# A change to a kernel

A Trainium2 kernel in raw Bass. Each change is traced through the code before it is run; then its result is given, and at the end why.

## The inputs

The reference program's inputs, by name, type and shape:

~~~text
x: float32 [4, 256, 256]
ctx_768: float32 [4, 4096, 192]
L0_xattn_Wq: float32 [256, 1024]
L0_xattn_Wk: float32 [192, 1024]
L0_xattn_Wv: float32 [192, 1024]
L0_xattn_Wo: float32 [1024, 256]
L0_xattn_bo: float32 [256]
L0_attn_q_w: float32 [256, 256]
L0_attn_k_w: float32 [256, 256]
L0_attn_v_w: float32 [256, 256]
L0_attn_Wq: float32 [16, 16, 16]
L0_attn_Wk: float32 [16, 16, 16]
L0_attn_g_w: float32 [256, 256]
L0_attn_g_b: float32 [256]
L0_attn_base_decay_logits: float32 [16, 16]
L0_attn_out_w: float32 [256, 256]
L0_attn_out_b: float32 [256]
L0_attn_ln_g: float32 [256]
L0_attn_ln_b: float32 [256]
L0_ffn_gate_w: float32 [8, 256]
L0_ffn_w1: float32 [8, 256, 256]
L0_ffn_b1: float32 [8, 256]
L0_ffn_w2: float32 [8, 256, 256]
L0_ffn_b2: float32 [8, 256]
L0_ffn_w3: float32 [8, 256, 256]
L0_ffn_b3: float32 [8, 256]
L0_ffn_sw1: float32 [512, 256]
L0_ffn_sw2: float32 [512, 256]
L0_ffn_sw3: float32 [256, 512]
~~~

## The kernel

This version passes the check below. Parts that the changes do not touch are left out, as marked.

~~~python
import concourse.bass as bass
from concourse import mybir
from contextlib import ExitStack
F32 = mybir.dt.float32
F32R = mybir.dt.float32r
ALU = mybir.AluOpType
ACT = mybir.ActivationFunctionType
AX = mybir.AxisListType
P = 128
DM = 256
ROWS = 256
RT = ROWS // P
KEYS = 4096
CTX = 192
HEADS = 16
DH = 64
CH = 512
NC = KEYS // CH
KT = CH // P
QH = 4
NG = HEADS // QH
EPS = 1e-5
MROW = 64
M2 = 96
def cross_attention(nc, nb, top, d):
    ctx = ExitStack()
    with ctx:
        def sb(name, shape, dt=F32):
            return ctx.enter_context(nc.sbuf_tensor(name, shape, dt))
        def sem(name):
            return ctx.enter_context(nc.semaphore(name))
        x1, ident, ones = top["x1"], top["ident"], top["ones"]
        NR = nb * RT
        C = sb("C", [P, 3, KEYS], F32R)
        craw = sb("craw", [P, 2, CH])
        KH = sb("KH", [P, 2, NC, CH], F32R)
        KL = sb("KL", [P, 2, NC, CH], F32R)
        V = sb("V", [P, NC * KT, QH * DH])
        PR = sb("PR", [P, 2, KT * ROWS])
# ... lines 40 to 44 left out
        Q1 = sb("Q1", [P, 2, 2, ROWS], F32R)
        Q2 = sb("Q2", [P, 2, 2, ROWS], F32R)
# ... lines 47 to 49 left out
        nmx = sb("nmx", [P, 2, RT])
# ... lines 51 to 65 left out
        ps = ctx.enter_context(nc.psum_tensor("ps1", [P, 8, 512], F32))
        psS, psK, psA, psO, psV, psM = ps[:, 0:2, :], ps[:, 2, :], ps[:, 3:5, :], ps[:, 5, :], ps[:, 6, :], ps[:, 7, :]
        x_in, c_in, wraw_in = sem("x_in"), sem("c_in"), sem("wraw_in")
        whi, wlo, wst, xst, xn_in = sem("whi"), sem("wlo"), sem("wst"), sem("xst"), sem("xn_in")
# ... lines 70 to 73 left out
        wq_in = [sem(f"wq_in{i}") for i in range(2)]
        wo_in = [sem(f"wo_in{i}") for i in range(2)]
        wv_in = sem("wv_in")
        k_ps, k_hi, k_lo = sem("k_ps"), sem("k_hi"), sem("k_lo")
        a_ps, a_max = sem("a_ps"), sem("a_max")
        s_ps, p_ready, pv_done = sem("s_ps"), sem("p_ready"), sem("pv_done")
        acc_done, fold_done = sem("acc_done"), sem("fold_done")
        o_sb = sem("o_sb")
        l_ps, rl_ready, out_ps, x_added = sem("l_ps"), sem("rl_ready"), sem("out_ps"), sem("x_added")
        q_ps, q_sb, q_hi, q_ready = sem("q_ps"), sem("q_sb"), sem("q_hi"), sem("q_ready")
        m_ready, m_ps, m_row = sem("m_ready"), sem("m_ps"), sem("m_row")
        v_ps, v_sb = sem("v_ps"), sem("v_sb")
        ln = norm_sems(sem, "n1")
        HS = 2 * 2 * NC
        V_JOB = {}
# ... lines 89 to 91 left out
        V_FIRST = sum(late for _, late in V_JOB.values())
        def loops(eng, quad):
            with eng.Fori(0, nb) as b:
                with eng.Fori(0, NG - 1) as g:
                    quad(b * NG + g, b, g, False)
                quad(b * NG + (NG - 1), b, NG - 1, True)
        block = ctx.enter_context(nc.Block())
        @block.sync
        def _(sp):
            def load_ctx(b, c, buf):
                sp.dma_start(crawb[buf], d["ctx"][bass.ds(b, 1), c].rearrange("o p t n -> p (o t) n")).then_inc(craw_in[buf], 16)
            def load_wk(p, slot):
                sp.dma_start(wk[:, slot, :, :].bitcast(F32), d["wk_split"][bass.ds(p, 1)].rearrange("o p t m -> p (o t) m")).then_inc(wk_in[slot], 16)
            def load_wq(p, slot):
                sp.dma_start(wq[:, slot, :, :], d["wq"][bass.ds(p, 1)].rearrange("o p t m -> p (o t) m")).then_inc(wq_in[slot], 16)
            def load_wo(p, slot):
                sp.dma_start(wo[:, slot, :, :], d["wo"][bass.ds(p, 1)].rearrange("o p h m -> p (o h) m")).then_inc(wo_in[slot], 16)
            def load_wv(g):
                sp.dma_start(wv[:].bitcast(F32), d["wv_split"][bass.ds(g, 1)].rearrange("o p t m -> p (o t) m")).then_inc(wv_in, 16)
            def load_xnT(b):
                sp.dma_start(xnT[:], d["xnT"][bass.ds(b, 1)].rearrange("o p t n -> p (o t) n")).then_inc(xn_in, 16)
            sp.dma_start(xin, d["x"]).then_inc(x_in, 16)
            sp.dma_start(rawk, d["wk"]).then_inc(wraw_in, 16)
            load_ctx(0, 0, 0)
            load_ctx(0, 1, 1)
            sp.dma_start(ident[:], d["ident"]).then_inc(c_in, 16)
            sp.dma_start(bo[:], d["bo"]).then_inc(c_in, 16)
            for p in range(2):
# ... lines 120 to 133 left out
            for b in range(nb):
                sp.dma_start(d["xnT"][b], xnT_all[:, :, b * ROWS:b * ROWS + ROWS]).then_inc(xst, 16)
            sp.wait_ge(xst, 16 * nb)
            load_xnT(0)
            load_wo(NC - 1, 1)
            load_wo(0, 0)
            for c in range(2, NC):
                sp.wait_ge(cready, c - 1)
                load_ctx(0, c, c % 2)
            def quad(it, b, g, last):
                for pi in range(2):
                    p = it * 2 + pi
                    of_next = lambda k: (g * 2 + pi + k) % (HEADS // 2)
                    sp.wait_ge(k_ps, NC * p + NC)
                    load_wk(of_next(2), pi)
                    sp.wait_ge(q_ps, p + 1)
                    load_wq(of_next(2), pi)
                    if pi == 1:
                        sp.wait_ge(v_ps, it * 16 + 16)
                        load_wv((g + 1) % NG)
                    if last and pi == 0:
                        sp.wait_ge(q_ps, p + 2)
                        load_xnT((b + 1) % nb)
                        for c in range(NC):
                            sp.wait_ge(cready, b * NC + NC + c)
                            load_ctx((b + 1) % nb, c, 0)
                    sp.wait_ge(out_ps, 2 * p + 3)
                    load_wo(of_next(1), (pi + 1) % 2)
            loops(sp, quad)
        @block.tensor
        def _(pe):
            bank = lambda r: ps[:, r % 4, :]
            pe.wait_ge(c_in, 32)
            transpose_rows(pe, ln, NR, lambda r: x1[:, RT + r, :], bank, ident)
            pe.wait_ge(ln["t_sb"], NR)
            def split_product(out, stationary, moving):
                for i, (w, c) in enumerate([(0, 0), (0, 1), (2, 0), (1, 2), (3, 2)]):
                    mm = pe.matmul(out, stationary(w, c), moving(w, c), start=(i == 0), stop=(i == 4))
                return mm
            def project_q(slot):
                for t in range(2):
                    mm = pe.matmul(psM[:, 0:ROWS], wq[:, slot, t, :], xnT[:, t, :], start=(t == 0), stop=(t == 1))
                mm.then_inc(q_ps, 1)
            def project_k(slot, c):
                split_product(psK, lambda w, _: wk[:, slot, w, :], lambda _, k: C[:, k, c * CH:c * CH + CH]).then_inc(k_ps, 1)
            def guess(slot, h, c):
                for t in range(RT):
                    pe.matmul(psA[:, t, :], Q1[:, slot, h, t * P:t * P + P], KH[:, h, c, :],
                              start=True, stop=True).then_inc(a_ps, 1)
            def project_v(u):
                for k in range(2):
                    t = 2 * u + k
                    mm = split_product(psV[:, k * 256:k * 256 + 256], lambda _, c: C[:, c, t * P:t * P + P],
                                       lambda w, _: wv[:, w, :])
                mm.then_inc(v_ps, 1)
            def scores(slot, h, c):
                for k in range(KT):
                    out = psS[:, k // 2, (k % 2) * ROWS:(k % 2) * ROWS + ROWS]
                    pe.matmul(out, KH[:, h, c, k * P:k * P + P], Q1[:, slot, h, :], start=True, stop=False)
                    mm = pe.matmul(out, KL[0:M2, h, c, k * P:k * P + P], Q2[0:M2, slot, h, :], start=False, stop=True)
                mm.then_inc(s_ps, 1)
            def weighted_sum(hd, h, c):
                for k in range(KT):
                    half = k % 2
                    mm = pe.matmul(psO[half * DH:half * DH + DH, h * ROWS:h * ROWS + ROWS], V[:, c * KT + k, hd * DH:hd * DH + DH],
                                   PR[:, h, k * ROWS:k * ROWS + ROWS],
                                   start=(c == 0 and k < 2 and h == 0), stop=(c == NC - 1 and k >= 2), skip_group_check=True)
                mm.then_inc(pv_done, 1)
            def row_sums():
                for h in range(2):
                    for t in range(RT):
                        mm = pe.matmul(psM[:, 2 * h + t:2 * h + t + 1], accf[:, h, t * P:t * P + P], ones[:, 0:1], start=True, stop=True)
                mm.then_inc(l_ps, 1)
            def project_out(slot, h):
                for t in range(RT):
                    mm = pe.matmul(psM[:, t * DM:t * DM + DM], Ot[:, h, t * P:t * P + P], wo[:, slot, h, :], start=True, stop=True)
                mm.then_inc(out_ps, 1)
            def max_row(h):
                for t in range(RT):
                    mm = pe.matmul(psM[MROW:MROW + 1, h * ROWS + t * P:h * ROWS + t * P + P], nmx[:, h, t:t + 1], ident[:, :],
                                   start=True, stop=True)
                mm.then_inc(m_ps, 1)
            pe.wait_ge(xn_in, 16)
            pe.wait_ge(wq_in[0], 16)
            project_q(0)
            pe.wait_ge(wk_in[0], 16)
            for c in range(NC):
                pe.wait_ge(cready, c + 1)
                if c > 0:
                    pe.wait_ge(k_lo, 2 * c)
                    pe.wait_ge(k_hi, 4 * c)
                project_k(0, c)
                for u in range(2 * c, min(2 * c + 2, V_FIRST)):
                    if u == 0:
                        pe.wait_ge(wv_in, 16)
                        pe.wait_ge(wlo, 2)
                    else:
                        pe.wait_ge(v_sb, u)
                    project_v(u)
                if c > 0:
                    if c == 1:
                        pe.wait_ge(q_ready, 1)
                    for h in range(2):
                        pe.wait_ge(k_hi, 4 * (c - 1) + 2 * h + 2)
                        if 2 * (c - 1) + h > 0:
                            pe.wait_ge(a_max, 4 * (c - 1) + 2 * h)
                        guess(0, h, c - 1)
            pe.wait_ge(init, 5)
            pe.sem_inc(pv_done, 1)
            pe.sem_inc(out_ps, 1)
            pe.sem_inc(m_ps, 1)
            for half in range(2):
                pe.matmul(psO[half * DH:half * DH + DH, :], V[:, 31, DH:2 * DH], PR[:, 1, 0:2 * ROWS],
                          start=True, stop=False, skip_group_check=True)
            def quad(it, b, g, last):
                for t in range(HS):
                    pi, c, h = t // (2 * NC), t % (2 * NC) // 2, t % 2
                    p, T = it * 2 + pi, it * HS + t
                    nslot = (pi + 1) % 2
                    chunk = NC * p + c
                    nchunk = chunk + NC
                    def sum_before():
                        pe.wait_ge(p_ready, T + 1)
                        u = (t - 1) % HS
                        if t > 0 and pi == 0:
                            pe.wait_ge(v_sb, it * 16 + 2 * (u % (2 * NC) // 2) + 2)
                        if t % (2 * NC) == 1:
                            pe.wait_ge(o_sb, p + 1)
                        weighted_sum(u // (2 * NC) * 2 + u % 2, u % 2, u % (2 * NC) // 2)
                    if c == 0 and h == 0:
                        for k in range(2):
                            pe.wait_ge(k_hi, 4 * (NC * p + NC - 1) + 2 * k + 2)
                            pe.wait_ge(a_max, 4 * (NC * p + NC - 1) + 2 * k)
                            guess(pi, k, NC - 1)
                            if k == 0:
                                sum_before()
                        pe.wait_ge(m_ready, 2 * p + 1)
                        pe.wait_ge(x_added, 4 * p + 4)
                        max_row(0)
                    if c == 0:
                        pe.wait_ge(m_row, 2 * p + 1 + h)
                    pe.wait_ge(k_lo, 2 * chunk + h + 1)
                    pe.wait_ge(p_ready, T + 1)
                    scores(pi, h, c)
                    if c == 0 and h == 0:
                        pe.wait_ge(m_ready, 2 * p + 2)
                        max_row(1)
                    if c == 0 and h == 1:
                        pe.wait_ge(wq_in[nslot], (it + 1 + pi) * 16)
                        if last and pi == 1:
                            pe.wait_ge(xn_in, (b + 2) * 16)
                        project_q(nslot)
                    if h == 1:
                        if c > 0:
                            if c == 1:
                                pe.wait_ge(q_ready, p + 2)
                            pe.wait_ge(k_hi, 4 * nchunk)
                            pe.wait_ge(a_max, 4 * (nchunk - 1))
                            guess(nslot, 0, c - 1)
                        if c == 0:
                            pe.wait_ge(wk_in[nslot], (it + 1 + pi) * 16)
                        if last and pi == 1:
                            pe.wait_ge(cready, b * NC + NC + c + 1)
                        pe.wait_ge(k_lo, 2 * nchunk)
                        if c == 0:
                            pe.wait_ge(k_hi, 4 * nchunk)
                        project_k(nslot, c)
                        if c > 0:
                            pe.wait_ge(a_max, 4 * (nchunk - 1) + 2)
                            guess(nslot, 1, c - 1)
                    if not (c == 0 and h == 0):
                        sum_before()
                    if t in V_JOB:
                        u, ahead = V_JOB[t]
                        if u == 0:
                            pe.wait_ge(wv_in, (it + 1) * 16 + 16)
                        pe.wait_ge(v_sb, (it + ahead) * 16 + u)
                        project_v(u)
                    if c == 2 and h == 0:
                        pe.wait_ge(fold_done, 4 * p + 4)
                        pe.wait_ge(q_sb, p + 2)
                        row_sums()
                    if c in (3, 4) and h == 0:
                        pe.wait_ge(rl_ready, p + 1)
                        pe.wait_ge(x_added, 4 * p + 2 * (c - 3) + 4)
                        pe.wait_ge(wo_in[nslot], (it + 1) * 16)
                        project_out(nslot, c - 3)
            loops(pe, quad)
            pairs = nb * HEADS // 2
            pe.wait_ge(p_ready, pairs * 2 * NC + 1)
            weighted_sum(QH - 1, 1, NC - 1)
            pe.wait_ge(fold_done, 4 * pairs + 4)
            pe.wait_ge(q_sb, pairs + 1)
            row_sums()
            pe.wait_ge(rl_ready, pairs + 1)
            pe.wait_ge(wo_in[1], (nb * NG + 1) * 16)
            pe.wait_ge(o_sb, pairs + 1)
            for h in range(2):
                pe.wait_ge(x_added, 4 * pairs + 2 * h + 4)
                project_out(1, h)
        @block.scalar
        def _(act):
            norm_sqrt(act, ln, rs)
            act.wait_ge(wraw_in, 16)
            act.activation(khf[:, 0:2048], rawk, ACT.Copy).then_inc(whi, 1)
            act.dma_start(rawv, d["wv"]).then_inc(wraw_in, 16)
            copy_rows(act, ln, NR, lambda r: ps[:, r % 4, :], xnT_all)
            def context_hi(c, buf):
                act.activation(C[:, 0:3:2, c * CH:c * CH + CH], crawb[buf], ACT.Copy).then_inc(chi, 1)
            def keys_hi(c):
                for h in range(2):
                    for half in range(2):
                        act.activation(KH[half * DH:half * DH + DH, h, c, :], psK[h * DH:h * DH + DH], ACT.Copy).then_inc(k_hi, 1)
            def scale_q():
                act.activation(qs[:], psM[:, 0:ROWS], ACT.Copy, scale=float(DH) ** -0.5).then_inc(q_sb, 1)
            def copy_max(slot, h):
                act.activation(Q2[MROW:MROW + 1, slot, h, :], psM[MROW:MROW + 1, h * ROWS:h * ROWS + ROWS], ACT.Copy).then_inc(m_row, 1)
            for c in range(2):
                act.wait_ge(craw_in[c], 16)
                context_hi(c, c)
            act.wait_ge(wraw_in, 32)
            act.activation(klf[:, 0:2048], rawv, ACT.Copy).then_inc(whi, 1)
            act.wait_ge(q_ps, 1)
            scale_q()
            act.wait_ge(wst, 128)
            for c in range(NC):
# ... lines 360 to 362 left out
                act.wait_ge(k_ps, c + 1)
                keys_hi(c)
            act.wait_ge(init, 5)
            act.sem_inc(p_ready, 1)
            def quad(it, b, g, last):
                for t in range(HS):
                    pi, c, h = t // (2 * NC), t % (2 * NC) // 2, t % 2
                    p, T = it * 2 + pi, it * HS + t
                    if c == 0 and h == 0:
                        act.wait_ge(pv_done, T + 2)
                        act.wait_ge(out_ps, 2 * p + 1)
                        act.activation(flat(Ot[:, :, :]), psO, ACT.Copy).then_inc(o_sb, 1)
                        act.wait_ge(m_ps, 2 * p + 2)
                        copy_max(pi, 0)
                    act.wait_ge(s_ps, T + 1)
                    act.wait_ge(pv_done, T + 1)
                    act.wait_ge(acc_done, T + 1)
                    act.activation(PR[:, h, :], flat(psS), ACT.Exp).then_inc(p_ready, 1)
                    if c == 0 and h == 0:
                        act.wait_ge(m_ps, 2 * p + 3)
                        copy_max(pi, 1)
                    if c == 0 and h == 1:
                        act.wait_ge(q_ps, p + 2)
                        act.wait_ge(q_ready, p + 1)
                        scale_q()
                    if h == 1:
                        act.wait_ge(k_ps, NC * (p + 1) + c + 1)
                        keys_hi(c)
                    if last and 4 <= t < 4 + 2 * NC and h == 0:
                        k = (t - 4) // 2
                        act.wait_ge(craw_in[0], 64 + (b * NC + k + 1) * 16)
                        act.wait_ge(k_ps, NC * (it * 2 + 1) + k + 1)
                        context_hi(k, 0)
            loops(act, quad)
            pairs = nb * HEADS // 2
            act.wait_ge(pv_done, pairs * 2 * NC + 2)
            act.wait_ge(out_ps, 2 * pairs + 1)
            act.activation(flat(Ot[:, :, :]), psO, ACT.Copy).then_inc(o_sb, 1)
        @block.vector
        def _(dve):
            def context_lo(c, buf):
                k = slice(c * CH, c * CH + CH)
                dve.tensor_tensor(C[:, 1, k], crawb[buf][:, 0, :], C[:, 0, k].bitcast(F32), ALU.subtract)
                dve.tensor_tensor(C[DH:, 2, k], crawb[buf][DH:, 1, :], C[DH:, 2, k].bitcast(F32), ALU.subtract).then_inc(cready, 1)
            def keys_lo(c, h):
                dve.tensor_tensor(KL[0:DH, h, c, :], psK[h * DH:h * DH + DH], KH[h * DH:h * DH + DH, h, c, :].bitcast(F32), ALU.subtract).then_inc(k_lo, 1)
            def chunk_max(h, c, t):
                dve.tensor_reduce(amx[:, h, t, c:c + 1], psA[:, t, :], AX.X, ALU.max).then_inc(a_max, 1)
            def negate_max(h):
                dve.tensor_reduce(nmx[:, h, :], amx[:, h, :, :], AX.X, ALU.max, negate=True).then_inc(m_ready, 1)
            def copy_v(u):
                dve.tensor_copy(flat(V[:, 2 * u:2 * u + 2, :]), psV).then_inc(v_sb, 1)
            def split_q(slot, before):
                dve.tensor_copy(qh[:], qs[:]).then_inc(q_hi, 1)
                dve.wait_ge(q_hi, before + 1)
                for h in range(2):
                    own = slice(h * DH, h * DH + DH)
                    dve.tensor_copy(Q1[0:DH, slot, h, :], qh[own, :].bitcast(F32))
                    dve.tensor_copy(Q2[0:DH, slot, h, :], qh[own, :].bitcast(F32))
                    ins = dve.tensor_tensor(Q1[DH:, slot, h, :], qs[own, :], qh[own, :].bitcast(F32), ALU.subtract)
                ins.then_inc(q_ready, 1)
            dve.memset(ones[:], 1.0)
            dve.memset(zero[:], 0.0)
            dve.memset(accf[:, :, :], 1.0)
            dve.memset(Q2[MROW:M2].bitcast(F32), 0.0).then_inc(init, 1)
            dve.wait_ge(x_in, 16)
            norm_vector(dve, ln, NR, lambda r: xin[:, r, :], lambda r: x1[:, RT + r, :], st6, mv, rs)
            dve.wait_ge(whi, 1)
            dve.tensor_tensor(khf[:, 2048:4096], rawk, khf[:, 0:2048].bitcast(F32), ALU.subtract).then_inc(wlo, 1)
# ... lines 432 to 437 left out
            dve.wait_ge(c_in, 32)
            dve.tensor_tensor(x1[:, RT:, :], xin, bo[:, :].unsqueeze(1).to_broadcast([P, NR, DM]), ALU.add).then_inc(init, 1)
            dve.memset(x1[:, 0:RT, :], 0.0)
            dve.wait_ge(init, 2)
            dve.memset(PR[:, 1, :], 0.0).then_inc(init, 1)
            dve.wait_ge(q_sb, 1)
            split_q(0, 0)
            dve.wait_ge(wst, 128)
            dve.memset(KL[MROW:M2].bitcast(F32), 0.0).then_inc(init, 1)
            dve.wait_ge(init, 4)
            dve.memset(KL[MROW:MROW + 1].bitcast(F32), 1.0)
            dve.wait_ge(xst, 16 * nb)
            dve.memset(V[:, 28:32, :], 0.0).then_inc(init, 1)
            for c in range(NC):
# ... lines 452 to 457 left out
                for h in range(2):
                    if c > 0:
                        for t in range(RT):
                            dve.wait_ge(a_ps, 4 * (c - 1) + 2 * h + t + 1)
                            chunk_max(h, c - 1, t)
                    if c < NC - 1:
                        dve.wait_ge(k_hi, 4 * c + 2 * h + 2)
                        keys_lo(c, h)
            def quad(it, b, g, last):
                for t in range(HS):
                    pi, c, h = t // (2 * NC), t % (2 * NC) // 2, t % 2
                    p = it * 2 + pi
                    nchunk = NC * (p + 1) + c
                    if c == 0 and h == 0:
                        for k in range(2):
                            for r in range(RT):
                                dve.wait_ge(a_ps, 4 * (NC * p + NC - 1) + 2 * k + r + 1)
                                chunk_max(k, NC - 1, r)
                            dve.wait_ge(a_max, 4 * (NC * p + NC - 1) + 2 * k + 2)
                            dve.wait_ge(m_ps, 2 * p + 1)
                            negate_max(k)
                        for k in range(2):
                            dve.wait_ge(k_hi, 4 * (NC * p + NC - 1) + 2 * k + 2)
                            keys_lo(NC - 1, k)
                    if c == 0 and h == 1:
                        dve.wait_ge(q_sb, p + 2)
                        split_q((pi + 1) % 2, p + 1)
                    if h == 1:
                        if c > 0:
                            for k in range(2):
                                if c == 1:
                                    dve.wait_ge(m_ready, 2 * p + 2)
                                for r in range(RT):
                                    dve.wait_ge(a_ps, 4 * (nchunk - 1) + 2 * k + r + 1)
                                    chunk_max(k, c - 1, r)
                                if k == 0 and c < NC - 1:
                                    for j in range(2):
                                        dve.wait_ge(k_hi, 4 * nchunk + 2 * j + 2)
                                        keys_lo(c, j)
                        else:
                            for j in range(2):
                                dve.wait_ge(k_hi, 4 * nchunk + 2 * j + 2)
                                keys_lo(c, j)
                    if t in V_JOB:
                        u, ahead = V_JOB[t]
                        dve.wait_ge(v_ps, (it + ahead) * 16 + u + 1)
                        copy_v(u)
                    if c == 2 and h == 0:
                        dve.wait_ge(l_ps, p + 1)
                        dve.wait_ge(x_added, 4 * p + 4)
                        dve.reciprocal(rl[:, :], psM[:, 0:2 * RT]).then_inc(rl_ready, 1)
                    if c in (3, 4) and h == 0:
                        k = c - 3
                        dve.wait_ge(rl_ready, p + 1)
                        dve.wait_ge(out_ps, 2 * p + k + 2)
                        dve.wait_ge(x_added, 4 * p + 2 * k + 4)
                        add_rows((p + NC - 1) // NC, k)
                    if last and 4 <= t < 4 + 2 * NC and h == 0:
                        k = (t - 4) // 2
                        dve.wait_ge(chi, b * NC + NC + k + 1)
                        context_lo(k, 0)
            def add_rows(slot, h):
                for t in range(RT):
                    row = x1[:, bass.ds(slot * RT + t, 1), :].rearrange("p o n -> p (o n)")
                    dve.scalar_tensor_tensor(out=row, in0=psM[:, t * DM:t * DM + DM], scalar=rl[:, 2 * h + t:2 * h + t + 1], in1=row,
                                             op0=ALU.mult, op1=ALU.add).then_inc(x_added, 1)
            dve.sem_inc(x_added, 4)
            loops(dve, quad)
            pairs = nb * HEADS // 2
            dve.wait_ge(l_ps, pairs + 1)
            dve.wait_ge(x_added, 4 * pairs + 4)
            dve.reciprocal(rl[:, :], psM[:, 0:2 * RT]).then_inc(rl_ready, 1)
            dve.wait_ge(rl_ready, pairs + 1)
            for h in range(2):
                dve.wait_ge(out_ps, 2 * pairs + h + 2)
                dve.wait_ge(x_added, 4 * pairs + 2 * h + 4)
                add_rows(nb, h)
            dve.wait_ge(x_added, 4 * pairs + 8)
        @block.gpsimd
        def _(pool):
            pool.wait_ge(init, 5)
            pool.sem_inc(acc_done, 2)
            pool.sem_inc(fold_done, 4)
            def quad(it, b, g, last):
                for t in range(HS):
                    pi, c, h = t // (2 * NC), t % (2 * NC) // 2, t % 2
                    p, T = it * 2 + pi, it * HS + t
                    pool.wait_ge(p_ready, T + 2)
                    if c == 0:
                        pool.wait_ge(fold_done, 4 * p + 2 * h + 2)
                        pool.tensor_tensor(acc[:, h, :], PR[:, h, :], zero[:, 0:1].to_broadcast([P, KT * ROWS]), ALU.add).then_inc(acc_done, 1)
                    else:
                        pool.wait_ge(acc_done, T + 1)
                        pool.tensor_tensor(acc[:, h, :], acc[:, h, :], PR[:, h, :], ALU.add).then_inc(acc_done, 1)
# ... lines 552 to 558 left out
def norm_sems(sem, name):
    return {k: sem(f"{name}_{k}") for k in ("stats", "mean", "var", "sqrt", "rstd", "normed", "t_ps", "t_sb")}
def norm_vector(dve, s, tiles, src, dst, st6, mv, rs, ready=None):
    for r in range(tiles):
        if ready:
# ... lines 564 to 568 left out
    dve.wait_ge(s["mean"], tiles)
    dve.tensor_scalar(rs[:], mv[:, :, 1], EPS, None, ALU.add).then_inc(s["var"], 1)
    dve.wait_ge(s["sqrt"], 1)
    dve.reciprocal(rs[:], rs[:]).then_inc(s["rstd"], 1)
# ... lines 573 to 575 left out
def norm_sqrt(act, s, rs):
    act.wait_ge(s["var"], 1)
    act.activation(rs[:], rs[:], ACT.Sqrt).then_inc(s["sqrt"], 1)
def transpose_rows(pe, s, tiles, src, bank, ident):
    for r in range(tiles):
        pe.wait_ge(s["normed"], r + 1)
        if r >= 4:
            pe.wait_ge(s["t_sb"], r - 3)
        for t in range(2):
            mm = pe.transpose(bank(r)[:, t * P:t * P + P], src(r)[:, t * P:t * P + P], ident[:, :])
        mm.then_inc(s["t_ps"], 1)
def copy_rows(act, s, tiles, bank, dst):
    for r in range(tiles):
        act.wait_ge(s["t_ps"], r + 1)
        act.activation(dst[:, :, r * P:r * P + P], bank(r)[:, 0:2 * P].rearrange("p (t n) -> p t n", t=2), ACT.Copy).then_inc(s["t_sb"], 1)
def recurrence(nc, nb, top, d):
    x1, ident = top["x1"], top["ident"]
    NR = nb * RT
    N = nb * ROWS
    HALVES = max(1, N // 512)
    W = N // HALVES
    G = 2
    ctx = ExitStack()
    with ctx:
        def sb(name, shape, dt=F32):
            return ctx.enter_context(nc.sbuf_tensor(name, shape, dt))
        def sem(name):
            return ctx.enter_context(nc.semaphore(name))
# ... lines 604 to 627 left out
        M = sb("M", [P, 2, N])
# ... lines 629 to 632 left out
        ps = ctx.enter_context(nc.psum_tensor("ps2", [P, 8, 512], F32))
# ... lines 634 to 643 left out
        NJ = len(pairs)
# ... lines 645 to 647 left out
        def _(sp):
            sp.dma_start(w6[:], d["w6"]).then_inc(w_in[0], 16)
            sp.dma_start(rope[:], d["rope"][:, :, 0:W]).then_inc(w_in[1], 16)
            sp.dma_start(gb[:], d["gb"]).then_inc(w_in[1], 16)
            sp.dma_start(dl[:], d["dl"]).then_inc(w_in[1], 16)
            sp.dma_start(seq[:], d["seq"][:, 0:N]).then_inc(w_in[1], 16)
            sp.dma_start(bd[:], d["bd"]).then_inc(w_in[1], 16)
            sp.dma_start(selv[:], d["selv"]).then_inc(w_in[2], 16)
            sp.dma_start(sely[:], d["sely"]).then_inc(w_in[2], 16)
            sp.dma_start(ow[:], d["ow"]).then_inc(w_in[3], 16)
            sp.dma_start(vecs[:], d["vecs"]).then_inc(w_in[3], 16)
        bank = lambda r: ps[:, 4 + r % 4, :]
        @block.tensor
        def _(pe):
# ... lines 662 to 665 left out
            def project(i, g, hf, out):
                for t in range(2):
                    mm = pe.matmul(out, w6[:, i, t, g * P:g * P + P], uT[:, t, cols(hf)], start=(t == 0), stop=(t == 1))
                return mm
            for n, (g, hf) in enumerate(pairs):
# ... lines 671 to 681 left out
                for i in range(2):
                    pe.wait_ge(rot_ready, 2 * n + i + 1)
                    if n:
                        pe.wait_ge([qr_ready, kk_ready][i], n)
                    pe.matmul(ps[:, 6 + i, 0:W], bd[:, i, g, :], rot[:, i, :], start=True, stop=True).then_inc(r_ps, 1)
            pe.wait_ge(qr_ready, NJ)
            pe.wait_ge(kk_ready, NJ)
            pe.wait_ge(vlo, NJ)
            pe.wait_ge(selr, 1)
            def broadcast_v(j, g, dd):
                for hf in range(HALVES):
                    out = ps[:, 2 * (j % 2) + hf, 0:W]
                    pe.matmul(out, selvr[:, dd, :], vh[:, g, cols(hf)], start=True, stop=False)
                    mm = pe.matmul(out, selvr[:, dd, :], vl[:, g, cols(hf)], start=False, stop=True)
                mm.then_inc(v_ps, 1)
            def sum_r(j, g, dd):
                k, e = dd // 4, dd % 4
                for hf in range(HALVES):
                    mm = pe.matmul(ps[32 * k:32 * k + 32, 4 + 2 * g + hf, 0:W], sely[:, e, :], qm[:, j % 2, cols(hf)],
                                   start=(e == 0), stop=(e == 3), skip_group_check=True)
                mm.then_inc(y_ps, 1)
# ... lines 703 to 722 left out
        def _(act):
# ... lines 724 to 727 left out
            act.wait_ge(w_in[2], 32)
            act.activation(selvr[:, :, :], selv[:, :, :], ACT.Copy).then_inc(selr, 1)
            for n, (g, hf) in enumerate(pairs):
                act.wait_ge(pr_ps, 4 * n + 3)
# ... lines 732 to 734 left out
                act.wait_ge(pr_ps, 4 * n + 4)
                act.activation(vh[:, g, cols(hf)], ps[:, 4, 0:W], ACT.Copy).then_inc(vhi, 1)
                act.wait_ge(r_ps, 2 * n + 1)
                act.activation(qr[:, g, cols(hf)], ps[:, 6, 0:W], ACT.Copy).then_inc(qr_ready, 1)
            for g in range(G):
                act.wait_ge(y_ps, 16 * g + 16)
                act.activation(yT[:, g, :].rearrange("p (a n) -> p a n", a=HALVES), ps[:, 4 + 2 * g:4 + 2 * g + HALVES, 0:W], ACT.Copy).then_inc(y_sb, 1)
            norm_sqrt(act, lo, rsc)
        @block.vector
        def _(dve):
# ... lines 745 to 747 left out
            for g in range(G):
                dve.tensor_scalar(dect[:, g, :], seq[:, :], dec[:, g:g + 1], None, ALU.mult).then_inc(dect_ready, 1)
            for n, (g, hf) in enumerate(pairs):
                for i in range(2):
# ... lines 752 to 783 left out
            dve.wait_ge(fin, 1)
            dve.tensor_tensor(x1[:, RT:, :], u[:, :, :], x1[:, RT:, :], ALU.add).then_inc(fin, 1)
            dve.wait_ge(fin, 2)
        @block.gpsimd
        def _(pool):
# ... lines 789 to 800 left out
            pool.tensor_tensor(u[:, :, :], u[:, :, :], vecs[:, 0, :].unsqueeze(1).to_broadcast([P, NR, DM]), ALU.add).then_inc(ub, 1)
            pool.tensor_tensor(x1[:, RT:, :], x1[:, RT:, :], vecs[:, 2, :].unsqueeze(1).to_broadcast([P, NR, DM]), ALU.add).then_inc(fin, 1)
def experts(nc, nb, top, d, out):
    x2, ident = top["x1"], top["ident"]
    NR = nb * RT
    N = nb * ROWS
    HALVES = max(1, N // 512)
    W = N // HALVES
    E = 8
    ctx = ExitStack()
    with ctx:
        def sb(name, shape, dt=F32):
            return ctx.enter_context(nc.sbuf_tensor(name, shape, dt))
        def sem(name):
            return ctx.enter_context(nc.semaphore(name))
# ... lines 816 to 840 left out
        ps = ctx.enter_context(nc.psum_tensor("ps3", [P, 8, 512], F32))
# ... lines 842 to 850 left out
        bank = lambda r: ps[:, 4 + r % 4, :]
        jobs = [(m, hf) for m in range(2) for hf in range(HALVES)]
        NJ = len(jobs)
# ... lines 854 to 867 left out
            def load_bc(slot, e):
                for k in range(2):
                    sp.dma_start(bc[:, slot, k, :], d["wm_rows"][bass.ds(e + k * E, 1), 0:N].to_broadcast([P, N])).then_inc(bc_in[slot], 16)
# ... lines 871 to 882 left out
        def _(pe):
# ... lines 884 to 903 left out
            for r in range(NR):
                if r >= 2:
                    pe.wait_ge(wm_sb, r - 1)
                pe.transpose(ps[0:2 * E, 6 + r % 2, 0:P], wm[:, r, :], ident[:, :]).then_inc(wm_ps, 1)
            pe.wait_ge(z_ready, 4 * HALVES)
            pe.wait_ge(wm_sb, NR)
            def layer(slot, a, src, m, hf, out):
                for t in range(2):
                    mm = pe.matmul(out, we[:, slot, a, t, m * P:m * P + P], src[:, t, cols(hf)], start=(t == 0), stop=(t == 1))
                return mm
            def expert(e, slot, first):
                pe.wait_ge(e_in[slot], first)
                base = e * NJ
                for n, (m, hf) in enumerate(jobs):
                    pe.wait_ge(t1_ready, base + n + 1)
                    layer(slot, 0, wT, m, hf, ps[:, n % 2, 0:W]).then_inc(h_ps, 1)
                    pe.wait_ge(t3_ready, base + n + 1)
                    layer(slot, 2, wT, m, hf, ps[:, 2 + n % 2, 0:W]).then_inc(x3_ps, 1)
                pe.wait_ge(h_ready, base + 2 * NJ)
                for n, (m, hf) in enumerate(jobs):
                    pe.wait_ge(xy_ready, base + n + 1)
                    layer(slot, 1, hT, m, hf, ps[:, 4 + n, 0:W]).then_inc(x2_ps, 1)
# ... lines 926 to 939 left out
        def _(act):
# ... lines 941 to 952 left out
            for r in range(NR):
                act.wait_ge(wm_ps, r + 1)
                act.activation(wmT[:, r * P:r * P + P], ps[0:2 * E, 6 + r % 2, 0:P], ACT.Copy).then_inc(wm_sb, 1)
            act.sem_inc(h_ready, NJ)
            def expert(e, k, loads):
                act.wait_ge(e_in[k], loads)
                for n, (m, hf) in enumerate(jobs):
                    act.wait_ge(t1_ready, e * NJ + n + 3)
                    act.wait_ge(x2_ps, e * NJ + 1)
                    act.activation(hT[:, m, cols(hf)], t1[:, m, cols(hf)], ACT.Silu, bias=be[:, k, 0, m:m + 1]).then_inc(h_ready, 1)
# ... lines 963 to 966 left out
        def _(dve):
            norm_vector(dve, ln, NR, lambda r: x2[:, RT + r, :], lambda r: w[:, r, :], st6, mv, rs)
            count = [0]
            def link(ins):
                count[0] += 1
                ins.then_inc(chain, 1)
                dve.wait_ge(chain, count[0])
# ... lines 974 to 1029 left out
            for r in range(NR):
                dve.wait_ge(f_ps, r + 1)
                dve.tensor_tensor(w[:, r, :], ps[:, r % 4, 0:DM], x2[:, RT + r, :], ALU.add).then_inc(added, 1)
                dve.wait_ge(added, r + 1)
                dve.tensor_tensor(w[:, r, :], w[:, r, :], ps[:, 4 + r % 4, 0:DM], ALU.add).then_inc(f_ready, 1)
        @block.gpsimd
        def _(pool):
            pool.wait_ge(t1_ready, 1)
            pool.sem_inc(y_ready, NJ)
            with pool.Fori(0, E) as e:
                for n, (m, hf) in enumerate(jobs):
                    pool.wait_ge(xy_ready, e * NJ + NJ + n + 1)
                    pool.wait_ge(y_ready, e * NJ + n + 1)
                    pool.tensor_tensor(yT[:, m, cols(hf)], yT[:, m, cols(hf)], t3m[:, m, cols(hf)], ALU.add).then_inc(y_ready, 1)
def build(nc, nb, d, x1_out):
    top_ctx = ExitStack()
    with top_ctx:
        def sb(name, shape, dt=F32):
            return top_ctx.enter_context(nc.sbuf_tensor(name, shape, dt))
        x1 = sb("x1", [P, (nb + 1) * RT, DM])
        top = dict(x1=x1, ident=sb("ident_sb", [P, P]), ones=sb("ones_sb", [P, 1]))
        cross_attention(nc, nb, top, d)
        recurrence(nc, nb, top, d)
        experts(nc, nb, top, d, x1_out)
NB = 4
SCRATCH = {"xnT": (NB, P, 2, ROWS), "wk_split": (HEADS // 2, P, 4, P), "wv_split": (NG, P, 4, QH * DH), "wm_rows": (16, NB * ROWS)}
def layout(I, nb):
    import numpy as np
    A = {}
# ... lines 1059 to 1081 left out
    A["rope"] = np.stack([np.tile(cos[dd // 2], (1, 2)), np.tile(sin[dd // 2], (1, 2)) * np.where(dd % 2, 1, -1).astype(f)[:, None]], 1)
# ... lines 1083 to 1106 left out
def kernel(**inputs):
    import numpy as np
    from concourse import bacc
    from concourse.bass_utils import run_bass_kernel_spmd
    arrays = layout({n: np.asarray(a) for n, a in inputs.items()}, NB)
    nc = bacc.Bacc("TRN2", target_bir_lowering=False, num_devices=1)
    d = {n: nc.dram_tensor("in_" + n, a.shape, F32, kind="ExternalInput").ap() for n, a in arrays.items()}
    d |= {n: nc.dram_tensor(n, shape, F32).ap() for n, shape in SCRATCH.items()}
    out = nc.dram_tensor("out_0", (P, NB * RT, DM), F32, kind="ExternalOutput").ap()
    build(nc, NB, d, out)
    r = run_bass_kernel_spmd(nc, [{"in_" + n: a for n, a in arrays.items()}], core_ids=[0])
    return np.ascontiguousarray(r.results[0]["out_0"].transpose(1, 0, 2).reshape(NB, ROWS, DM))
~~~

## The check

Each version is built for the chip and then run in the instruction-level simulator with its race detector on. The run must end, and the outputs must be finite and agree with the reference within bounds. A version can fail by a data race, a semaphore race, a deadlock, NaN or inf, wrong values, a read of memory that it has not written, or a refusal by the build. The simulator fills memory that was never written with NaN and refuses most reads of bytes that still belong to an earlier tile.

## Change 1, to the kernel above

~~~diff
--- before.py
+++ after.py
@@ -176,8 +176,10 @@
                 mm.then_inc(q_ps, 1)
             def project_k(slot, c):
                 split_product(psK, lambda w, _: wk[:, slot, w, :], lambda _, k: C[:, k, c * CH:c * CH + CH]).then_inc(k_ps, 1)
-            def guess(slot, h, c):
+            def guess(slot, h, c, before):
                 for t in range(RT):
+                    if before is not None:
+                        pe.wait_ge(a_max, before + t - 1)
                     pe.matmul(psA[:, t, :], Q1[:, slot, h, t * P:t * P + P], KH[:, h, c, :],
                               start=True, stop=True).then_inc(a_ps, 1)
             def project_v(u):
@@ -186,11 +188,22 @@
                     mm = split_product(psV[:, k * 256:k * 256 + 256], lambda _, c: C[:, c, t * P:t * P + P],
                                        lambda w, _: wv[:, w, :])
                 mm.then_inc(v_ps, 1)
+            def scores_part(part, slot, h, c, k, start=True):
+                out = psS[:, k // 2, (k % 2) * ROWS:(k % 2) * ROWS + ROWS]
+                if part == 0:
+                    return pe.matmul(out, KH[:, h, c, k * P:k * P + P], Q1[:, slot, h, :], start=start, stop=False, skip_group_check=True)
+                return pe.matmul(out, KL[0:M2, h, c, k * P:k * P + P], Q2[0:M2, slot, h, :], start=False, stop=True, skip_group_check=True)
             def scores(slot, h, c):
                 for k in range(KT):
-                    out = psS[:, k // 2, (k % 2) * ROWS:(k % 2) * ROWS + ROWS]
-                    pe.matmul(out, KH[:, h, c, k * P:k * P + P], Q1[:, slot, h, :], start=True, stop=False)
-                    mm = pe.matmul(out, KL[0:M2, h, c, k * P:k * P + P], Q2[0:M2, slot, h, :], start=False, stop=True)
+                    scores_part(0, slot, h, c, k)
+                    mm = scores_part(1, slot, h, c, k)
+                mm.then_inc(s_ps, 1)
+            def scores_without_max(slot, h):
+                for k in range(KT):
+                    scores_part(0, slot, h, 0, k, start=(k % 2 == 0))
+            def scores_with_max(slot, h):
+                for k in range(KT):
+                    mm = scores_part(1, slot, h, 0, k)
                 mm.then_inc(s_ps, 1)
             def weighted_sum(hd, h, c):
                 for k in range(KT):
@@ -210,7 +223,7 @@
                 mm.then_inc(out_ps, 1)
             def max_row(h):
                 for t in range(RT):
-                    mm = pe.matmul(psM[MROW:MROW + 1, h * ROWS + t * P:h * ROWS + t * P + P], nmx[:, h, t:t + 1], ident[:, :],
+                    mm = pe.matmul(psM[MROW:MROW + 1, ROWS + t * P:ROWS + t * P + P], nmx[:, h, t:t + 1], ident[:, :],
                                    start=True, stop=True)
                 mm.then_inc(m_ps, 1)
             pe.wait_ge(xn_in, 16)
@@ -235,9 +248,7 @@
                         pe.wait_ge(q_ready, 1)
                     for h in range(2):
                         pe.wait_ge(k_hi, 4 * (c - 1) + 2 * h + 2)
-                        if 2 * (c - 1) + h > 0:
-                            pe.wait_ge(a_max, 4 * (c - 1) + 2 * h)
-                        guess(0, h, c - 1)
+                        guess(0, h, c - 1, 4 * (c - 1) + 2 * h if 2 * (c - 1) + h > 0 else None)
             pe.wait_ge(init, 5)
             pe.sem_inc(pv_done, 1)
             pe.sem_inc(out_ps, 1)
@@ -260,58 +271,66 @@
                         if t % (2 * NC) == 1:
                             pe.wait_ge(o_sb, p + 1)
                         weighted_sum(u // (2 * NC) * 2 + u % 2, u % 2, u % (2 * NC) // 2)
-                    if c == 0 and h == 0:
-                        for k in range(2):
-                            pe.wait_ge(k_hi, 4 * (NC * p + NC - 1) + 2 * k + 2)
-                            pe.wait_ge(a_max, 4 * (NC * p + NC - 1) + 2 * k)
-                            guess(pi, k, NC - 1)
-                            if k == 0:
-                                sum_before()
-                        pe.wait_ge(m_ready, 2 * p + 1)
-                        pe.wait_ge(x_added, 4 * p + 4)
-                        max_row(0)
-                    if c == 0:
-                        pe.wait_ge(m_row, 2 * p + 1 + h)
-                    pe.wait_ge(k_lo, 2 * chunk + h + 1)
-                    pe.wait_ge(p_ready, T + 1)
-                    scores(pi, h, c)
-                    if c == 0 and h == 0:
-                        pe.wait_ge(m_ready, 2 * p + 2)
-                        max_row(1)
-                    if c == 0 and h == 1:
-                        pe.wait_ge(wq_in[nslot], (it + 1 + pi) * 16)
-                        if last and pi == 1:
-                            pe.wait_ge(xn_in, (b + 2) * 16)
-                        project_q(nslot)
-                    if h == 1:
-                        if c > 0:
-                            if c == 1:
-                                pe.wait_ge(q_ready, p + 2)
-                            pe.wait_ge(k_hi, 4 * nchunk)
-                            pe.wait_ge(a_max, 4 * (nchunk - 1))
-                            guess(nslot, 0, c - 1)
+                    def next_keys():
                         if c == 0:
                             pe.wait_ge(wk_in[nslot], (it + 1 + pi) * 16)
                         if last and pi == 1:
                             pe.wait_ge(cready, b * NC + NC + c + 1)
                         pe.wait_ge(k_lo, 2 * nchunk)
-                        if c == 0:
-                            pe.wait_ge(k_hi, 4 * nchunk)
                         project_k(nslot, c)
-                        if c > 0:
-                            pe.wait_ge(a_max, 4 * (nchunk - 1) + 2)
-                            guess(nslot, 1, c - 1)
-                    if not (c == 0 and h == 0):
-                        sum_before()
-                    if t in V_JOB:
+                    def next_guess(slot, k, n, c):
+                        pe.wait_ge(k_hi, 4 * n + 2 * k + 2)
+                        guess(slot, k, c, 4 * n + 2 * k)
+                    def v_job():
                         u, ahead = V_JOB[t]
                         if u == 0:
                             pe.wait_ge(wv_in, (it + 1) * 16 + 16)
                         pe.wait_ge(v_sb, (it + ahead) * 16 + u)
                         project_v(u)
+                    if c == 0 and h == 0:
+                        next_guess(pi, 0, nchunk - 1, NC - 1)
+                        pe.wait_ge(wq_in[nslot], (it + 1 + pi) * 16)
+                        if last and pi == 1:
+                            pe.wait_ge(xn_in, (b + 2) * 16)
+                        pe.wait_ge(x_added, 4 * p + 4)
+                        project_q(nslot)
+                        sum_before()
+                        next_guess(pi, 1, nchunk - 1, NC - 1)
+                        pe.wait_ge(p_ready, T + 1)
+                        scores_without_max(pi, 0)
+                        pe.wait_ge(m_ready, 2 * p + 1)
+                        pe.wait_ge(q_sb, p + 2)
+                        max_row(0)
+                        if t in V_JOB:
+                            v_job()
+                        pe.wait_ge(m_row, 2 * p + 1)
+                        scores_with_max(pi, 0)
+                    elif c == 0:
+                        next_keys()
+                        pe.wait_ge(m_ready, 2 * p + 2)
+                        max_row(1)
+                        pe.wait_ge(p_ready, T + 1)
+                        scores_without_max(pi, 1)
+                        pe.wait_ge(m_row, 2 * p + 2)
+                        scores_with_max(pi, 1)
+                        sum_before()
+                    else:
+                        pe.wait_ge(k_lo, 2 * chunk + h + 1)
+                        pe.wait_ge(p_ready, T + 1)
+                        scores(pi, h, c)
+                        if h == 0:
+                            if c == 1:
+                                pe.wait_ge(q_ready, p + 2)
+                            next_guess(nslot, 0, nchunk - 1, c - 1)
+                            sum_before()
+                            next_guess(nslot, 1, nchunk - 1, c - 1)
+                        else:
+                            next_keys()
+                            sum_before()
+                    if t in V_JOB and not (c == 0 and h == 0):
+                        v_job()
                     if c == 2 and h == 0:
                         pe.wait_ge(fold_done, 4 * p + 4)
-                        pe.wait_ge(q_sb, p + 2)
                         row_sums()
                     if c in (3, 4) and h == 0:
                         pe.wait_ge(rl_ready, p + 1)
@@ -347,7 +366,7 @@
             def scale_q():
                 act.activation(qs[:], psM[:, 0:ROWS], ACT.Copy, scale=float(DH) ** -0.5).then_inc(q_sb, 1)
             def copy_max(slot, h):
-                act.activation(Q2[MROW:MROW + 1, slot, h, :], psM[MROW:MROW + 1, h * ROWS:h * ROWS + ROWS], ACT.Copy).then_inc(m_row, 1)
+                act.activation(Q2[MROW:MROW + 1, slot, h, :], psM[MROW:MROW + 1, ROWS:2 * ROWS], ACT.Copy).then_inc(m_row, 1)
             for c in range(2):
                 act.wait_ge(craw_in[c], 16)
                 context_hi(c, c)
@@ -369,11 +388,14 @@
                     pi, c, h = t // (2 * NC), t % (2 * NC) // 2, t % 2
                     p, T = it * 2 + pi, it * HS + t
                     if c == 0 and h == 0:
+                        act.wait_ge(q_ps, p + 2)
+                        act.wait_ge(q_ready, p + 1)
+                        scale_q()
+                        act.wait_ge(m_ps, 2 * p + 2)
+                        copy_max(pi, 0)
                         act.wait_ge(pv_done, T + 2)
                         act.wait_ge(out_ps, 2 * p + 1)
                         act.activation(flat(Ot[:, :, :]), psO, ACT.Copy).then_inc(o_sb, 1)
-                        act.wait_ge(m_ps, 2 * p + 2)
-                        copy_max(pi, 0)
                     act.wait_ge(s_ps, T + 1)
                     act.wait_ge(pv_done, T + 1)
                     act.wait_ge(acc_done, T + 1)
@@ -381,10 +403,6 @@
                     if c == 0 and h == 0:
                         act.wait_ge(m_ps, 2 * p + 3)
                         copy_max(pi, 1)
-                    if c == 0 and h == 1:
-                        act.wait_ge(q_ps, p + 2)
-                        act.wait_ge(q_ready, p + 1)
-                        scale_q()
                     if h == 1:
                         act.wait_ge(k_ps, NC * (p + 1) + c + 1)
                         keys_hi(c)
@@ -468,33 +486,27 @@
                     pi, c, h = t // (2 * NC), t % (2 * NC) // 2, t % 2
                     p = it * 2 + pi
                     nchunk = NC * (p + 1) + c
-                    if c == 0 and h == 0:
+                    if h == 0:
+                        n = nchunk - 1
                         for k in range(2):
+                            if c == 1:
+                                dve.wait_ge(m_ready, 2 * p + 2)
                             for r in range(RT):
-                                dve.wait_ge(a_ps, 4 * (NC * p + NC - 1) + 2 * k + r + 1)
-                                chunk_max(k, NC - 1, r)
-                            dve.wait_ge(a_max, 4 * (NC * p + NC - 1) + 2 * k + 2)
-                            dve.wait_ge(m_ps, 2 * p + 1)
-                            negate_max(k)
-                        for k in range(2):
-                            dve.wait_ge(k_hi, 4 * (NC * p + NC - 1) + 2 * k + 2)
-                            keys_lo(NC - 1, k)
-                    if c == 0 and h == 1:
-                        dve.wait_ge(q_sb, p + 2)
-                        split_q((pi + 1) % 2, p + 1)
-                    if h == 1:
-                        if c > 0:
-                            for k in range(2):
-                                if c == 1:
-                                    dve.wait_ge(m_ready, 2 * p + 2)
-                                for r in range(RT):
-                                    dve.wait_ge(a_ps, 4 * (nchunk - 1) + 2 * k + r + 1)
-                                    chunk_max(k, c - 1, r)
-                                if k == 0 and c < NC - 1:
+                                dve.wait_ge(a_ps, 4 * n + 2 * k + r + 1)
+                                chunk_max(k, (c - 1) % NC, r)
+                            if c == 0:
+                                dve.wait_ge(a_max, 4 * n + 2 * k + 2)
+                                dve.wait_ge(m_ps, 2 * p + 1)
+                                negate_max(k)
+                                if k == 0:
                                     for j in range(2):
-                                        dve.wait_ge(k_hi, 4 * nchunk + 2 * j + 2)
-                                        keys_lo(c, j)
-                        else:
+                                        dve.wait_ge(k_hi, 4 * n + 2 * j + 2)
+                                        keys_lo(NC - 1, j)
+                    else:
+                        if c == 0:
+                            dve.wait_ge(q_sb, p + 2)
+                            split_q((pi + 1) % 2, p + 1)
+                        if c < NC - 1:
                             for j in range(2):
                                 dve.wait_ge(k_hi, 4 * nchunk + 2 * j + 2)
                                 keys_lo(c, j)
~~~

### Trace

1. Hunks, in order.
- `guess` gains `before` and waits per tile `a_max >= before + t - 1`; psA banks 3, 4.
- `scores_part`, `scores_without_max`, `scores_with_max`: psS banks 0, 1, `start=(k % 2 == 0)`, `skip_group_check`; `s_ps`.
- `max_row` writes `psM[64, 256:512]` (bank 7) for both heads.
- Prologue `guess` gets `before`.
- PE `quad`: `project_q` moves to c=0, h=0; `max_row(1)` to c=0, h=1; next guesses to h=0; `k_hi` waits before `project_k` go; the `k_lo` wait at c=0 goes; `q_sb` before `row_sums` goes.
- `copy_max` reads `psM[64, 256:512]`.
- ACT: `scale_q` and `copy_max(pi, 0)` move ahead of the `Ot` copy.
- DVE: `chunk_max` moves to h=0; `keys_lo(NC - 1, j)` moves between the two `negate_max`; `keys_lo(c, j)` stays at h=1.

2. Does a guess overwrite psA early? Each `chunk_max` adds 1 to `a_max`; guess (n, k) tile t is count 4n+2k+t+1 on `a_ps` and `a_max`. The previous reader of `psA[:, t]` is count 4n+2k+t-1, which is `before + t - 1`. For n=7, k=0: t=0 waits 27, t=1 waits 28. `chunk_max` number 27 reads bank 3, number 28 bank 4. The two tiles are separate banks, so writing bank 3 while DVE reads bank 4 is legal. The prologue (c=1, h=1) waits 1 and 2. Numbering: c=0 uses n = 8p+7, c=1 uses 8p+8, c=7 uses 8p+14, the next pair's c=0 uses 8p+15; PE and DVE agree.

3. psS accumulation. k=0 and k=1 share bank 0, k=2 and k=3 bank 1. The Trainium skill, "PSUM — Partial Sum Buffer", says a start clears the written bits of the whole bank on the quadrants written, and a matmul without it overwrites where bits are clear. k=0 clears bank 0 on all 128 partitions, k=1 overwrites columns 256:512, and the part-1 matmuls add onto set bits. No other start reaches banks 0, 1 in between: `max_row` uses bank 7, `project_v` bank 6. The previous Exp read is covered by `pe.wait_ge(p_ready, T + 1)` before `scores_without_max`. Values come out right.

4. KL at c=0 without `k_lo >= 2*chunk + h + 1`? `KL[.., 0]` of pair p is written by DVE at pair p-1, c=0, h=1 (`k_lo` 16p+1, 16p+2). PE at pair p-1, c=1, h=1 waits `k_lo >= 2*(8p+1)` = 16p+2 in `next_keys`. For p=0 the prologue waits `k_lo >= 2c`. Covered by an earlier wait.

5. psK overwrite by `project_k` without `k_hi`. `next_keys` waits `k_lo >= 2*nchunk`. Both `keys_lo` of chunk nchunk-1 finish by then, and the second followed `dve.wait_ge(k_hi, 4n + 4)`. The h=0 step before also waits `k_hi >= 4*(nchunk-1) + 4` in `next_guess(.., 1, ..)`. The ACT reads are done. On the bank itself: `keys_lo(c, 0)` reads partitions 0:64 while ACT may read 64:128, different quadrants.

6. KH and KL reuse. `keys_hi(c)` at h=1 overwrites `KH[:, :, c]`. On ACT it follows `act.wait_ge(s_ps, T + 1)`, so this step's scores are complete, including c=0 where `project_k` now precedes them. `keys_lo(0, j)` waits on `k_hi` from that `keys_hi`, so KL is rewritten after `scores_with_max(pi, 1)`. `keys_lo(7, j)` at c=0 waits `k_hi >= 4n+2j+2`, raised after the prior pair's c=7, h=1 scores.

7. psM at c=0, h=0. `project_q` writes `psM[:, 0:256]` after `x_added >= 4p+4`, so the `add_rows` reads are over; the last `copy_max` was awaited through `m_row >= 2p` in the prior pair. `max_row(0)` waits `q_sb >= p+2`, so `scale_q` has left bank 7. `copy_max(pi, 0)` waits `m_ps >= 2p+2`. `max_row(1)` now writes the same bytes `psM[64, 256:512]`; PE passed `m_row >= 2p+1` before `scores_with_max(pi, 0)`, so the first copy is complete. `copy_max(pi, 1)` waits `m_ps >= 2p+3`. `row_sums` loses `q_sb >= p+2`, already waited at c=0, h=0. The PSUM writes of `max_row` both carry start, and only bits are cleared, so t=0's data survives.

8. `scale_q` overwrites `qs`: it waits `q_ready >= p+1`, the prior `split_q`. `split_q` writes `Q1/Q2[.., nslot]` after `q_sb >= p+2`, which follows `project_q`, issued after all of the prior pair's matmuls on that slot; the Trainium skill, "TensorE: Matmul & The Clock Gate", states matmuls complete in program order. The same holds for `copy_max` into `Q2[64, pi, h]` via `m_ps`. `wq` and `xnT` reloads wait `q_ps`, whose counts are unchanged.

9. `amx` and `nmx`. `chunk_max(k, 0)` at c=1 waits `m_ready >= 2p+2`. `negate_max(k)` waits `a_max >= 4n+2k+2` and `m_ps >= 2p+1`, the prior `max_row(1)`. Counts match the old ones.

10. Deadlock walk, p=0, t=0. PE guess(7,0) needs `k_hi >= 30` from the ACT prologue. `project_q` needs `wq_in[1] >= 16`, the same value as before; its load is in lines left out. `sum_before` at t=0 needs `p_ready >= 1`, then `pv_done` = 2. DVE: `chunk_max` ×2, `negate_max(0)`, `keys_lo(7, j)` with `k_hi >= 32`, all available, then `a_ps` 31, 32. PE guess(7,1) waits `a_max` 29, 30: met. ACT `scale_q` needs `q_ps >= 2`, `q_ready >= 1`; then PE `max_row(0)`, ACT `copy_max`, PE `v_job`, scores. ACT's `Ot` copy needs `pv_done >= 2` and `out_ps >= 1`: met. At t=1 PE `next_keys` needs `k_lo >= 16`, `max_row(1)` needs `m_ready >= 2`; ACT does Exp(t=0), then `copy_max(pi, 1)`. PE waits `p_ready >= 2`, `m_row >= 2`, then `sum_before` needs `o_sb >= 1`. No cycle.

11. Loads for moved waits. `wq[nslot]` for pair p+1 is issued by SP in section p-1 after `k_ps >= 8(p-1)+8` and `q_ps >= p`; both come from pair p-2 and p-1's first step or earlier. `xn_in >= (b+2)*16` at last, pi=1: SP issues it in the pi=0 section after `q_ps >= p+2`, reached at pair p's t=0. SP's `out_ps >= 2p+3` waits depend on c=3, 4. Nothing waits on a later PE step.

12. V jobs. The contents of `V_JOB` are left out. At t=0, `v_job` follows `sum_before`, so the read of V chunk 7 is complete before `v_ps` rises. Elsewhere it still follows `sum_before`. DVE `copy_v(u)` at step t comes after DVE's own step work, which depends on PE work issued before `v_job` or on ACT `keys_hi` at h=1, which needs `s_ps` and `k_ps` issued earlier in that step. PE waiting `v_sb` for a prior job finds no dependence on a later PE step.

13. Context reload. `context_hi(k)` waits `k_ps >= 8*(2it+1)+k+1`, from PE step 2k+1; `project_k` did not move steps. `context_lo` at h=0 now follows `chunk_max`, fed by that step's guesses. PE's `cready` wait at pi=1 is met since t up to 18 supplies k=7, needed at t=31, and k=0 at t=4, needed at t=17.

14. Weighing. No unordered access or cycle was found. The riskiest new accesses are `max_row(1)` reusing `psM[64, 256:512]`, closed by `pe.wait_ge(m_row, 2 * p + 1)`, and `project_k` without `k_hi`, closed by the `k_hi` wait in `next_guess` and `pe.wait_ge(k_lo, 2 * nchunk)`. The forecast is a pass.

Verdict before the run: it passes the check (chance of passing: 80 in 100).

### Result

The version passed the check.

## Why change 1 passed

A near version failed with a data race:

~~~text
PsumBankConflict: PSUM bank conflict (core 0): PE WRITE(ps1) and the earlier Activation READ(ps1) both use PSUM bank 7, partitions 64-95, and nothing orders them: the earlier instruction is Activation instruction #54 and engine PE is only synchronized with Activation instructions through #53.
Prior Instruction I-3699 : ACT Activation wait:S[q_ready]>=R[Activation_tmp_3696] out=[dt.float32@qs_set:[[256, 128], [1, 256]]] in=[dt.float32@ps1_set+3584:[[4096, 128], [1, 256]], 0, 0.125, 0] func=ActivationFunctionType.Copy  update:S[q_sb]++1
[cut]
~~~

From that version to this one:

~~~diff
--- before.py
+++ after.py
@@ -300,4 +300,5 @@
                         scores_without_max(pi, 0)
                         pe.wait_ge(m_ready, 2 * p + 1)
+                        pe.wait_ge(q_sb, p + 2)
                         max_row(0)
                         if t in V_JOB:
@@ -331,5 +332,4 @@
                     if c == 2 and h == 0:
                         pe.wait_ge(fold_done, 4 * p + 4)
-                        pe.wait_ge(q_sb, p + 2)
                         row_sums()
                     if c in (3, 4) and h == 0:
~~~

The tightest place is PSUM bank 7 at `c == 0 and h == 0`. The change moves `project_q` and `scale_q` to this step. ACT reads `psM[:, 0:ROWS]` on all 128 partitions just before PE's `max_row(0)` writes partition 64, columns 256:512, of the same bank. The columns are disjoint. The Trainium skill, "PSUM — Partial Sum Buffer", states that two engines collide in one bank × quadrant even at different addresses, and the message applies the same rule. `pe.wait_ge(q_sb, p + 2)` before `max_row(0)` orders the pair: the prologue's `scale_q` gives 1, pair p's gives p+2.

The near version had that wait only before `row_sums()` at c=2. Its prior instruction I-3699 is `scale_q`: output `qs`, offset 3584 = 7 × 512, scale 0.125, `q_sb` incremented. The PE write is cut from the message. It is likely `max_row(0)`, whose partition 64 lies in quadrant 64-95. The `m_ready` wait does not help, since `negate_max(0)` depends on nothing after `scale_q`.

In the original kernel `scale_q` ran at h=1, after both `max_row` calls, and the wait before `row_sums()` covered the next pair. That wait can now go, because the same value was already awaited at c=0. A chip run: not run.

The trace in hindsight. Step 7 decided it: "`max_row(0)` waits `q_sb >= p+2`, so `scale_q` has left bank 7" is the line the near version lacked at that place. Step 14 ranked two other accesses as riskiest and left this one out. Step 10 rested on left-out lines for the first `wq_in[1]` load, and step 12 on the left-out contents of `V_JOB`. The simulator pass settles both for this run: no deadlock and no race was reported there.

To carry over. When a ScalarE read of a PSUM bank is moved ahead of a matmul into that bank, check for a wait on the reader's semaphore before the matmul. Disjoint columns do not separate two engines within one bank × quadrant.
